# A change to a kernel

A Trainium2 kernel in raw Bass. Each change is traced through the code before it is run; then its result is given, and at the end why.

## The inputs

From the reference program:

~~~python
kernel_name = 'mk_gps_d2_gnn_r32_1842f0'
~~~

The reference program's inputs, by name, type and shape:

~~~text
x: float32 [625, 1024]
src: int32 [10625]
dst: int32 [10625]
edge_weight: float32 [10625]
L0_gnn_W: float32 [1024, 1024]
L0_mix_gamma1: float32 [1024]
L0_mix_beta1: float32 [1024]
L0_mix_wq: float32 [1024, 16, 64]
L0_mix_wk: float32 [1024, 16, 64]
L0_mix_wv: float32 [1024, 16, 64]
L0_mix_wo: float32 [16, 64, 1024]
L0_mix_w1: float32 [1024, 128]
L0_mix_b1: float32 [128]
L0_mix_w2: float32 [128, 1024]
L0_mix_b2: float32 [1024]
L0_ffn_gate_w: float32 [1024, 8]
L0_ffn_gate_up_w: float32 [8, 1024, 128]
L0_ffn_down_w: float32 [8, 64, 1024]
L1_gnn_rms_w: float32 [1024]
L1_gnn_W_down: float32 [1024, 256]
L1_gnn_Wl: float32 [256, 256]
L1_gnn_Wr: float32 [256, 256]
L1_gnn_att: float32 [4, 64]
L1_gnn_W_up: float32 [256, 1024]
L1_mix_Wq: float32 [1024, 1024]
L1_mix_Wk: float32 [1024, 1024]
L1_mix_Wv: float32 [1024, 1024]
L1_mix_Wo: float32 [1024, 1024]
L1_mix_bo: float32 [1024]
L1_mix_proj: float32 [266, 64]
L1_ffn_gate_w: float32 [16, 1024]
L1_ffn_We1: float32 [16, 511, 1024]
L1_ffn_be1: float32 [16, 511]
L1_ffn_We3: float32 [16, 511, 1024]
L1_ffn_be3: float32 [16, 511]
L1_ffn_We2: float32 [16, 1023, 512]
L1_ffn_be2: float32 [16, 1023]
L1_ffn_Ws1: float32 [1023, 1024]
L1_ffn_bs1: float32 [1023]
L1_ffn_Ws3: float32 [1023, 1024]
L1_ffn_bs3: float32 [1023]
L1_ffn_Ws2: float32 [1023, 1024]
L1_ffn_bs2: float32 [1023]
~~~

## The kernel

This version passes the check below. Parts that the changes do not touch are left out, as marked.

~~~python
from contextlib import ExitStack
import concourse.bass as bass
from concourse import mybir
F32 = mybir.dt.float32
BF16 = mybir.dt.bfloat16
F32R = mybir.dt.float32r
F16 = mybir.dt.float16
I32 = mybir.dt.int32
ACT = mybir.ActivationFunctionType
ALU = mybir.AluOpType
AX = mybir.AxisListType
P = 128
# ... lines 13 to 17 left out
HALF = 512
# ... lines 19 to 27 left out
BLK = 128
NBLK = (2 * N + NE1 * (BLK - 1)) // BLK
# ... lines 30 to 36 left out
    def mark(self, ins, by=1):
# ... lines 38 to 52 left out
class Ring:
    def __init__(self, banks, filled, emptied):
        self.banks, self.filled, self.emptied = banks, filled, emptied
        self.made = self.taken = 0
    def produce(self, pe):
        if self.made >= len(self.banks):
            pe.wait_ge(self.emptied, self.made - len(self.banks) + 1)
        self.made += 1
        return self.banks[(self.made - 1) % len(self.banks)]
    def consume(self, eng):
        self.taken += 1
        eng.wait_ge(self.filled, self.taken)
        return self.banks[(self.taken - 1) % len(self.banks)]
# ... lines 66 to 68 left out
class Weights:
# ... lines 70 to 85 left out
    def free(self, sem, value):
        self.freed.append((sem, value))
# ... lines 88 to 94 left out
def gps_kernel(nc, a, out):
    ctx = ExitStack()
    with ctx:
        def sem(name):
            return ctx.enter_context(nc.semaphore(name))
        def sb(name, shape, dt=F32, scope=ctx):
            return scope.enter_context(nc.sbuf_tensor(name, shape, dt))
# ... lines 102 to 113 left out
        token_d = dram("token_d", (AHEAD * BLK, 2), I32)
        routed_d = dram("routed_d", (2 * N + AHEAD * BLK, D))
# ... lines 116 to 126 left out
        banks = [ctx.enter_context(nc.psum_tensor(f"bank{i}", [P, HALF], F32)) for i in range(8)]
        d_filled, d_emptied = sem("d_filled"), sem("d_emptied")
        s_filled, s_emptied = sem("s_filled"), sem("s_emptied")
        dring = Ring(banks[0:4], d_filled, d_emptied)
        sring = Ring(banks[4:8], s_filled, s_emptied)
# ... lines 132 to 182 left out
        def dve_add_to_res(v, beside=None):
            for n, (t, cols, bank) in enumerate(rows_tiles(v)):
# ... lines 185 to 200 left out
        def pe_keep_busy(pe, n):
            sring.wait_empty(pe)
            for _ in range(n):
                pe.matmul(banks[7][:, 0:P], ones[:], ones[:], start=True, stop=True)
        def pe_transposes(pe, src, chunks=K):
            for k in range(chunks):
# ... lines 207 to 210 left out
                ins.then_inc(ring.filled, 1)
            for g in range(chunks // 4):
# ... lines 213 to 217 left out
                ins.then_inc(ring.filled, 1)
# ... lines 219 to 235 left out
        def pe_gemm_rows(pe, act_t, halves=2, chunks=K, beside=None):
            for h in range(halves):
                w = wt.take(pe)
                for t in range(T):
# ... lines 240 to 244 left out
                    if t == T - 1:
                        wt.free(dring.filled, dring.made)
                    if beside:
                        beside(h * T + t)
        def pe_gemm_cols(pe, act_t, halves=2, chunks=K, ring=dring):
            for h in range(halves):
                w = wt.take(pe)
                for m in range(4):
                    for at, n in TOKEN_PIECES:
# ... lines 254 to 257 left out
                        ins.then_inc(ring.filled, 1)
                wt.free(ring.filled, ring.made)
        def pe_gemm_slot(pe, act_t, chunks):
# ... lines 261 to 269 left out
            wt.free(dring.filled, dring.made)
# ... lines 271 to 334 left out
        with nc.Block() as block:
# ... lines 336 to 475 left out
            def _(v):
# ... lines 477 to 486 left out
                for n, (t, cols, bank) in enumerate(rows_tiles(v)):
# ... lines 488 to 492 left out
                for n, (m, cols, bank) in enumerate(cols_tiles(v)):
# ... lines 494 to 527 left out
            def _(s):
                def load_rows(c):
                    for k, row in enumerate((pid_d, a["edge_w"])):
# ... lines 531 to 584 left out
        with nc.Block() as block:
            @block.tensor
            def _(pe):
# ... lines 588 to 616 left out
                wt.free(dring.filled, dring.made)
# ... lines 618 to 732 left out
        with nc.Block() as block:
# ... lines 734 to 779 left out
            def _(s):
# ... lines 781 to 785 left out
                for t in range(T):
                    silu_done.mark(s.activation(sg[:, t, :].rearrange("r (e c) -> r e c", c=FF0),
                                                gu[:, t, :].rearrange("r (e c) -> r e c", c=2 * FF0)[:, :, 0:FF0],
                                                ACT.Silu))
# ... lines 790 to 809 left out
        with nc.Block() as block:
            @block.tensor
            def _(pe):
# ... lines 813 to 835 left out
                wt.free(dring.filled, dring.made)
# ... lines 837 to 991 left out
        with nc.Block() as block:
# ... lines 993 to 1019 left out
            def _(pe):
# ... lines 1021 to 1052 left out
                for u in range(UNITS + Q_LAG + 3):
                    h, t, p0 = u // T, u % T, DH * (u // T % 2)
                    if u < UNITS:
                        if u >= 1:
                            pe.wait_ge(hsem["k_exp"], u)
                        pe.matmul(banks[0][0:R, 0:M], k1_t[p0:p0 + DH, h // 2, tok(t)], proj[p0:p0 + DH, :],
                                  start=True, stop=True).then_inc(hsem["k_prod"], 1)
                    q = u - Q_LAG
                    if 0 <= q < UNITS:
# ... lines 1062 to 1064 left out
                        pe.matmul(banks[1 + q % 2][0:R, 0:M], q1_t[p0:p0 + DH, h // 2, tok(t)], proj[p0:p0 + DH, :],
                                  start=True, stop=True).then_inc(hsem["q_prod"], 1)
                    k = u - 1
                    if 0 <= k < UNITS:
# ... lines 1069 to 1073 left out
                        for c, (m0, m) in enumerate(CH):
                            ins = pe.matmul(banks[4 + h % 2][0:m, c * WIDE:(c + 1) * WIDE], kf[:, k % 2, m0:m0 + m],
# ... lines 1076 to 1079 left out
                    if 0 <= q < UNITS:
# ... lines 1081 to 1087 left out
                        for c, (m0, m) in enumerate(CH):
                            ins = pe.matmul(banks[6 + h % 2][0:R, at:at + 2 * (DH + 1)], qf_t[0:m, q % 2, c, :],
# ... lines 1090 to 1093 left out
                    if 0 <= q < UNITS:
# ... lines 1095 to 1099 left out
                        for c in range(3):
                            ins = pe.transpose(banks[3][0:MC, c * R:(c + 1) * R], qf[:, q % 2, c * MC:(c + 1) * MC],
# ... lines 1102 to 1136 left out
            def _(v):
# ... lines 1138 to 1153 left out
                for n, (t, cols, bank) in enumerate(rows_tiles(v)):
# ... lines 1155 to 1192 left out
                for u in range(UNITS + Q_LAG + 4):
                    q = u - Q_LAG
                    if 0 <= q < UNITS:
                        h, t = q // T, q % T
                        v.wait_ge(hsem["q_prod"], q + 1)
                        dve_step.mark(v.tensor_reduce(q_top[:, q % 2, 0:1], banks[1 + q % 2][0:R, 0:M], AX.X, ALU.max))
# ... lines 1199 to 1202 left out
                    if 0 <= q < UNITS and q % T == T - 1:
                        h = q // T
                        v.wait_ge(hsem["q_used"], q + 1)
                        rows_o = banks[6 + h % 2][0:R, 0:T * (DH + 1)].rearrange("r (t d) -> r t d", d=DH + 1)
# ... lines 1207 to 1212 left out
                    if 0 <= k < UNITS and k % T == T - 1:
# ... lines 1214 to 1217 left out
                        for c, (m0, m) in enumerate(CH):
                            ins = v.tensor_copy(context[0:m, h % 2, c, 0:DH + 1],
                                                banks[4 + h % 2][0:m, c * WIDE:c * WIDE + DH + 1])
# ... lines 1221 to 1248 left out
                for n, (t, cols, bank) in enumerate(rows_tiles(v)):
# ... lines 1250 to 1263 left out
            def _(s):
# ... lines 1265 to 1268 left out
                for side, buf in enumerate((q1_t, k1_t)):
# ... lines 1270 to 1275 left out
                for u in range(UNITS + Q_LAG + 2):
                    if u < UNITS:
# ... lines 1278 to 1281 left out
                        s.activation(kf[:, u % 2, :], banks[0][0:R, 0:M], ACT.Exp, bias=neg_k[:, t, h:h + 1])\
                            .then_inc(hsem["k_exp"], 1)
                    q = u - Q_LAG - 2
                    if 0 <= q < UNITS:
# ... lines 1286 to 1288 left out
                        turned = banks[3][0:MC, 0:3 * R].rearrange("p (c r) -> p c r", r=R)
# ... lines 1290 to 1296 left out
                    if 0 <= q < UNITS:
# ... lines 1298 to 1302 left out
                        s.activation(qf[:, q % 2, 0:M], banks[1 + q % 2][0:R, 0:M], ACT.Exp, bias=q_top[:, q % 2, 1:2])\
# ... lines 1304 to 1376 left out
        earlier = sb("earlier", [P, P], scope=s12)
        before = sb("before", [R, T + 1, NE1], scope=s12)
# ... lines 1379 to 1401 left out
        with nc.Block() as block:
            @block.tensor
            def _(pe):
# ... lines 1405 to 1410 left out
                for m in range(4 * 2):
# ... lines 1412 to 1420 left out
                    if m % 4 == 3:
                        wt.free(sring.filled, sring.made)
# ... lines 1423 to 1440 left out
            def _(v):
# ... lines 1442 to 1459 left out
                for n in range(1, -(-N // BLK)):
                    step(v.scalar_tensor_tensor(out=blocks[:], in0=count[:], scalar=float(n * BLK), in1=blocks[:],
# ... lines 1462 to 1469 left out
                step(v.scalar_tensor_tensor(out=pos[:], in0=blocks[:].unsqueeze(1).to_broadcast([R, T, NE1]),
                                            scalar=float(BLK), in1=pos[:], op0=ALU.mult, op1=ALU.add))
                for n, (scale, shift) in enumerate(((-1.0, FAR), (1.0, 1.0))):
# ... lines 1473 to 1490 left out
                for n, (m, cols, bank) in enumerate(cols_tiles(v)):
# ... lines 1492 to 1505 left out
            def _(s):
# ... lines 1507 to 1509 left out
                for m in range(K):
                    for at, n in TOKEN_PIECES:
                        bank = sring.consume(s)
                        s.activation(hid_t[:, m, at:at + n], bank[:, 0:n], ACT.Silu, bias=bs13[:, 0, m:m + 1])\
# ... lines 1514 to 1520 left out
            def _(pool):
                pool_rank(pool, r1, NE1)
                pool_step.mark(pool.memset(earlier[:], 0.0))
                pool_step.mark(pool.memset(no_node[:, :, 0], 0))
                pool_step.mark(pool.memset(sq_sum[:], 0.0))
                after(pool, pool_step)
                ffn_consts.mark(pool.affine_select(out=earlier[:], in_=earlier[:], compare_op=ALU.is_ge, fill=1.0,
                                                   base=0, pattern=[[-1, P]], channel_multiplier=1))
                for n in range(2):
                    for place in range(2):
                        ffn_consts.mark(pool.iota(node_id[:, n, :, place], [[R, T]], base=n * place * N,
                                                  channel_multiplier=1))
                ffn_consts.mark(pool.iota(no_node[:, :, 1], [[1, AHEAD]], base=2 * N, channel_multiplier=AHEAD))
                ffn_consts.mark(pool.iota(blk_i[:], [[1, AHEAD]], base=0, channel_multiplier=0))
                after(pool, ffn_consts)
                pool.dma_start(token_d.rearrange("(p j) o -> p (j o)", p=BLK),
                               no_node[:].rearrange("p j o -> p (j o)")).then_inc(tokens_out, 16)
                pool.wait_ge(slots_made, 1)
                pool.wait_ge(tokens_out, 16)
                after(pool, ffn_consts)
                for n in range(2):
                    for t in range(T):
                        pool.indirect_dma_start(
                            out=token_d, out_offset=bass.IndirectOffsetOnAxis(ap=slot_i[:, n, t:t + 1], axis=0),
                            in_=node_id[:, n, t, :], in_offset=None).then_inc(tokens_out, 16)
                n = 0
                for m in range(K):
                    for at, cols in TOKEN_PIECES:
                        n += 1
                        pool.wait_ge(units_made, n)
                        pool_step.mark(pool.tensor_tensor(hid_sq[:, at:at + cols], hid_t[:, m, at:at + cols],
                                                          hid_t[:, m, at:at + cols], ALU.mult))
                        after(pool, pool_step)
                        pool.tensor_tensor(sq_sum[:, at:at + cols], sq_sum[:, at:at + cols],
                                           hid_sq[:, at:at + cols], ALU.add).then_inc(squares_made, 1)
                        pool.wait_ge(squares_made, n)
                pool.wait_ge(tokens_out, 16 * (2 * T + 1))
                pool.dma_start(node_of[:], token_d.rearrange("(j p) o -> p j o", p=BLK),
                               allow_slow_non_contiguous=True).then_inc(nodes_in, 16)
                pool.wait_ge(nodes_in, 16)
            @block.sync
            def _(sp):
                sp.dma_start(gate16[:], a["gate16"]).then_inc(ffn_in, 16)
                sp.dma_start(bs13[:, 0, :], a["L1_bs1"]).then_inc(ffn_in, 16)
                sp.dma_start(bs13[:, 1, :], a["L1_bs3"]).then_inc(ffn_in, 16)
                sp.dma_start(bs2_b[:], a["L1_bs2"].to_broadcast([R, D])).then_inc(ffn_in, 16)
                sp.wait_ge(normed.sem, normed.n)
                sp.dma_start(xn3_d.rearrange("(t p) d -> p t d", p=R), shared[:]).then_inc(xn3_out, 16)
                wt.issue(sp)
                sp.wait_ge(slots_made, 1)
                for j in range(2):
                    expert = sp.value_load(expert_i[0:1, j:j + 1], min_val=0, max_val=NE1 - 1)
                    for m in range(3):
                        sp.wait_ge(*wt.freed[len(wt.sources) - SLOTS_W + 3 * j + m])
                        load_expert(sp, expert, m, 3 * j + m)
        s12.close()
        s13 = scope()
        picked = sb("picked", [P, 2, D], scope=s13)
        picked_t = sb("picked_t", [P, 2, K, BLK], scope=s13)
        gate_t = sb("gate_t", [P, 2, 4, BLK], scope=s13)
        unit_t = sb("unit_t", [P, 2, 4, BLK], scope=s13)
        unit_sq = sb("unit_sq", [P, 4, BLK], scope=s13)
        row_sq = sb("row_sq", [P, BLK], scope=s13)
        unit_step = sem("unit_step")
        index_of = sb("index_of", [P, 2], I32, scope=s13)
        place_of = sb("place_of", [P, 2], I32, scope=s13)
        place_ready, gather_ready = sem("place_ready"), sem("gather_ready")
        unit_sum = sb("unit_sum", [1, 2, BLK], scope=s13)
        b13 = sb("b13", [P, 2, 8], scope=s13)
        b2_b = sb("b2_b", [P, 2, D], scope=s13)
        out_rows = sb("out_rows", [P, 2, D], scope=s13)
        squares = sb("squares", [R, D], scope=s13)
        products = sb("products", [R, D], scope=s13)
        small = sb("small", [R, 24, T], scope=s13)
        picks = wring[:].rearrange("p s c -> p (s c)")[0:R, 0:2 * T * D].rearrange("r (n t d) -> r n t d", n=2, t=T)
        picks_in = [sem(f"picks_in_{t}") for t in range(T)]
        squared_rows, rooted = Steps(sem("squared_rows")), Steps(sem("rooted"))
        to_root, tail = Steps(sem("to_root")), Steps(sem("tail"))
        scales_made, first_scaled, second_added = sem("scales_made"), sem("first_scaled"), sem("second_added")
        blocks_done, z_made, res_done, out_in = sem("blocks_done"), sem("z_made"), sem("res_done"), sem("out_in")
# ... lines 1601 to 1607 stand in the diff
        stored = [sem("stored_0"), sem("stored_1")]
        (ta_filled, tb_filled, picked_made, g_filled, u_filled, gates_made, hidden_made, hidden_squared,
         sums_filled, sums_clipped, units_timed, o_filled, o_made) = (sem("routed_" + n) for n in (
             "ta_filled", "tb_filled", "picked_made", "g_filled", "u_filled", "gates_made", "hidden_made",
             "hidden_squared", "sums_filled", "sums_clipped", "units_timed", "o_filled", "o_made"))
        bias_rows = a["expert_b13"].rearrange("(e p) c -> e p c", p=P)
        with nc.Block() as block:
            def pair_loop(eng, body):
                pairs = eng.value_load(pairs_i[0:1, 0:1], min_val=1, max_val=PAIRS)
                body(0, 0, 0, True)
                body(1, 0, 1, True)
                with eng.Fori(1, PAIRS) as i:
                    with eng.If(pairs > i):
                        body(2 * i, i, 0, False)
                        body(2 * i + 1, i, 1, False)
                return pairs
            def load_biases(s, j, parity):
                expert = s.value_load(expert_i[0:1, bass.ds(j, 1)], min_val=0, max_val=NE1 - 1)
                s.dma_start(b13[:, parity, :], bias_rows[bass.ds(expert, 1), :, :]
                            .rearrange("e p c -> (e p) c")).then_inc(biases_in[parity], 16)
                s.dma_start(b2_b[:, parity, :], a["expert_b2"][bass.ds(expert, 1), :].to_broadcast([P, D]))\
                    .then_inc(biases_in[parity], 16)
            @block.tensor
            def _(pe):
                pe_wait_evacuated(pe)
                def transposes(s):
                    for bank, k0, filled in ((bank_ta, 0, ta_filled), (bank_tb, 4, tb_filled)):
                        for k in range(4):
                            ins = pe.transpose(bank[:, k * BLK:(k + 1) * BLK], picked[:, s, (k0 + k) * P:(k0 + k + 1) * P],
                                               ident[:])
# ... lines 1638 to 1660 stand in the diff
                                .then_inc(sums_filled, 1)
                        if c == 0:
                            pe.wait_ge(units_timed, j + 1)
                        for h, bank in enumerate((bank_o0, bank_o1)):
                            ins = pe.matmul(bank[:], unit_t[:, s, c, :], w[:, c * D + h * HALF:c * D + (h + 1) * HALF],
                                            start=(c == 1), stop=(c == 0))
                            if c == 0:
                                ins.then_inc(o_filled, 1)
                pe.wait_ge(picked_in[0], 16)
                transposes(0)
                pair_loop(pe, routed)
                for t in range(T - 1):
                    pe.wait_ge(second_added, t + 1)
                    for h in range(2):
                        cols = slice(h * HALF, (h + 1) * HALF)
                        pe.matmul(banks[2 * t + h][0:R, :], ident[0:R, 0:R], picks[:, 0, t, cols],
                                  start=True, stop=False)
                        ins = pe.matmul(banks[2 * t + h][0:R, :], ident[0:R, 0:R], shared[:, t, cols],
                                        start=False, stop=True)
                    ins.then_inc(z_made, 1)
            @block.vector
            def _(v):
                def evac():
                    return bank_tb[:].rearrange("p (k n) -> p k n", n=BLK)
# ... lines 1685 to 1698 stand in the diff
                        v.wait_ge(sums_filled, j)
                    v.tensor_reduce(row_sq[:], unit_sq[:].rearrange("p c n -> p n c"), AX.X, ALU.add)\
                        .then_inc(hidden_squared, 1)
                    v.wait_ge(tb_filled, j + 2)
                    v.tensor_copy(picked_t[:, 1 - s, 4:8, :], evac()).then_inc(picked_made, 1)
                    v.wait_ge(sums_filled, j + 1)
                    v.tensor_scalar(unit_sum[:, s, :], bank_time[0:1, 0:BLK], 1.0, 1e-6, ALU.add, ALU.max)\
                        .then_inc(sums_clipped, 1)
                    if not first:
                        v.wait_ge(stored[s], 16 * i)
                    for h, bank in enumerate((bank_o0, bank_o1)):
                        v.wait_ge(o_filled, 2 * j + 1 + h)
                        cols = slice(h * HALF, (h + 1) * HALF)
                        v.tensor_tensor(out_rows[:, s, cols], bank[:], b2_b[:, s, cols], ALU.add).then_inc(o_made, 1)
                def step(ins):
                    tail.mark(ins)
                    after(v, tail)
                def root_of(dst, value, halves):
                    v.sem_inc(to_root.sem, 1)
                    to_root.n += 1
                    v.wait_ge(rooted.sem, to_root.n)
                    step(v.reciprocal(halves, dst))
                    step(v.scalar_tensor_tensor(out=halves, in0=value, scalar=0.5, in1=halves, op0=ALU.mult, op1=ALU.mult))
                    step(v.scalar_tensor_tensor(out=dst, in0=dst, scalar=0.5, in1=halves, op0=ALU.mult, op1=ALU.add))
                def inverse_norm(inner):
                    step(v.tensor_scalar(small[:, E, :], inner, 1e-6, None, ALU.max))
                    root_of(small[:, ROOT, :], small[:, E, :], small[:, HALVES.start, :])
                    step(v.reciprocal(small[:, INV, :], small[:, ROOT, :]))
                def tiny(out, in0, in1, op):
                    step(v.tensor_tensor(out, in0, in1, op))
                def fused(out, in0, scalar, in1, op0, op1):
                    step(v.scalar_tensor_tensor(out=out, in0=in0, scalar=scalar, in1=in1, op0=op0, op1=op1))
                pair_loop(v, routed)
                w = w_pick
                t1, t2, t3 = (small[:, TIMES.start + n, :] for n in range(3))
                tmp = [small[:, TMP.start + n, :] for n in range(3)]
                inv, y0 = small[:, INV, :], small[:, Y0, :]
                for t in range(T):
                    v.wait_ge(picks_in[t], 32)
                    tail.mark(v.tensor_tensor_reduce(products[:], picks[:, 0, t, :], picks[:, 1, t, :], 1.0, 0.0,
                                                     ALU.mult, ALU.add, small[:, DOT.start, t:t + 1]))
                    after(v, tail)
                v.wait_ge(squared_rows.sem, 3 * T)
                step(v.tensor_scalar(small[:, S, :], small[:, S, :], 1.0, 1e-6, ALU.add, ALU.max))
                root_of(small[:, TIMES, :], small[:, S, :], small[:, HALVES, :])
                tiny(small[:, WT, :], w[:], small[:, TIMES.start:TIMES.start + 2, :], ALU.mult)
                step(v.tensor_copy(shared[:, :, 0], t3))
                fused(tmp[0], t1, 2.0, w[:, 0, :], ALU.mult, ALU.add)
                tiny(tmp[0], tmp[0], w[:, 0, :], ALU.mult)
                step(v.tensor_scalar(tmp[0], tmp[0], 1.0, None, ALU.add))
                inverse_norm(tmp[0])
                tiny(small[:, A, :], w[:, 0, :], inv, ALU.mult)
                fused(y0, small[:, WT.start, :], 1.0, inv, ALU.add, ALU.mult)
                tiny(tmp[0], y0, t2, ALU.mult)
                tiny(tmp[1], small[:, A, :], small[:, DOT.start, :], ALU.mult)
                tiny(tmp[0], tmp[0], tmp[1], ALU.subtract)
                fused(tmp[0], tmp[0], 2.0, w[:, 1, :], ALU.mult, ALU.add)
                tiny(tmp[0], tmp[0], w[:, 1, :], ALU.mult)
                step(v.tensor_scalar(tmp[0], tmp[0], 1.0, None, ALU.add))
                inverse_norm(tmp[0])
                tiny(small[:, C.start, :], small[:, A, :], inv, ALU.mult)
                v.sem_inc(scales_made, 1)
                tiny(small[:, C.start + 1, :], w[:, 1, :], inv, ALU.mult)
                tiny(y0, y0, small[:, WT.start + 1, :], ALU.add)
                tiny(y0, y0, inv, ALU.mult)
                for t in range(T):
                    v.wait_ge(first_scaled, t + 1)
                    step(v.scalar_tensor_tensor(out=picks[:, 0, t, :], in0=picks[:, 1, t, :],
                                                scalar=small[:, C.start + 1, t:t + 1], in1=picks[:, 0, t, :],
                                                op0=ALU.mult, op1=ALU.add))
                    tail.mark(v.tensor_tensor_reduce(products[:, 1:], picks[:, 0, t, 1:], shared[:, t, 1:], 1.0, 0.0,
                                                     ALU.mult, ALU.add, small[:, DOT.start + 1, t:t + 1]))
                    step(v.tensor_copy(picks[:, 0, t, 0:1], y0[:, t:t + 1]))
                    v.sem_inc(second_added, 1)
                tail.mark(v.tensor_tensor(picks[:, 1, T - 1, :], picks[:, 0, T - 1, :], shared[:, T - 1, :], ALU.add))
                tiny(tmp[0], y0, t3, ALU.mult)
                tiny(tmp[0], tmp[0], small[:, DOT.start + 1, :], ALU.subtract)
                step(v.tensor_scalar(tmp[0], tmp[0], 2.0, 2.0, ALU.mult, ALU.add))
                inverse_norm(tmp[0])
                for t in range(T - 1):
                    v.wait_ge(z_made, t + 1)
                    for h in range(2):
                        cols = slice(h * HALF, (h + 1) * HALF)
                        ins = v.scalar_tensor_tensor(out=res[:, t, cols], in0=banks[2 * t + h][0:R, :],
                                                     scalar=inv[:, t:t + 1], in1=res[:, t, cols],
                                                     op0=ALU.mult, op1=ALU.add)
                    ins.then_inc(res_done, 1)
                v.scalar_tensor_tensor(out=res[:, T - 1, :], in0=picks[:, 1, T - 1, :], scalar=inv[:, T - 1:T],
                                       in1=res[:, T - 1, :], op0=ALU.mult, op1=ALU.add).then_inc(res_done, 1)
            @block.scalar
            def _(s):
                def evac():
                    return bank_ta[:].rearrange("p (k n) -> p k n", n=BLK)
                load_biases(s, 0, 0)
                load_biases(s, 1, 1)
                def square(row, n, t):
                    if squared_rows.n:
                        after(s, squared_rows)
                    squared_rows.mark(s.activation(squares[:], row, ACT.Square, accum_out=small[:, n, t:t + 1]))
                for t in range(T):
                    square(shared[:, t, :], 2, t)
                s.wait_ge(ta_filled, 1)
                s.activation(picked_t[:, 0, 0:4, :], evac(), ACT.Copy).then_inc(picked_made, 1)
# ... lines 1802 to 1809 stand in the diff
                    s.activation(picked_t[:, 1 - p, 0:4, :], evac(), ACT.Copy).then_inc(picked_made, 1)
                    s.wait_ge(sums_clipped, j + 1)
                    s.activation(unit_t[0:1, p, 0, :], unit_sum[:, p, :], ACT.Sqrt).then_inc(units_timed, 1)
                    s.wait_ge(o_made, 2 * j + 2)
                    load_biases(s, j + 2, p)
                pair_loop(s, routed)
                for t in range(T):
                    s.wait_ge(picks_in[t], 32)
                    for n in range(2):
                        square(picks[:, n, t, :], n, t)
                s.wait_ge(to_root.sem, 1)
                rooted.mark(s.activation(small[:, TIMES, :], small[:, S, :], ACT.Sqrt))
                for n in range(2, 5):
                    if n == 4:
                        s.wait_ge(scales_made, 1)
                        for t in range(T):
                            s.activation(picks[:, 0, t, :], picks[:, 0, t, :], ACT.Copy,
                                         scale=small[:, C.start, t:t + 1]).then_inc(first_scaled, 1)
                    s.wait_ge(to_root.sem, n)
                    rooted.mark(s.activation(small[:, ROOT, :], small[:, E, :], ACT.Sqrt))
            @block.gpsimd
            def _(pool):
                def gather(j, s, index):
                    pool.indirect_dma_start(out=picked[:, s, :], out_offset=None, in_=xn3_d,
                                            in_offset=bass.IndirectOffsetOnAxis(ap=index, axis=0))\
                        .then_inc(picked_in[s], 16)
                def routed(j, i, s, first):
                    pool.wait_ge(ta_filled, j + 1)
                    pool.wait_ge(tb_filled, j + 1)
                    pool.wait_ge(nodes_in, 16)
                    pool.tensor_copy(index_of[:, s:s + 1], node_of[:, bass.ds(j + 2, 1), 0]).then_inc(index_copied, 1)
                    if not first:
                        pool.wait_ge(stored[s], 16 * i)
                    pool.tensor_copy(place_of[:, s:s + 1], node_of[:, bass.ds(j, 1), 1]).then_inc(index_copied, 1)
                    pool.wait_ge(index_copied, 2 * j + 2)
                    pool.sem_inc(gather_ready, 1)
                    gather(j + 2, s, index_of[:, s:s + 1])
                    pool.wait_ge(o_made, 2 * j + 2)
                    pool.sem_inc(place_ready, 1)
                    pool.indirect_dma_start(out=routed_d,
                                            out_offset=bass.IndirectOffsetOnAxis(ap=place_of[:, s:s + 1], axis=0),
                                            in_=out_rows[:, s, :], in_offset=None).then_inc(stored[s], 16)
                pool.wait_ge(xn3_out, 16)
                for j in range(2):
                    gather(j, j, node_of[:, j, 0:1])
                pairs = pair_loop(pool, routed)
                for p in range(2):
                    pool.wait_ge(stored[p], pairs * 16)
                    pool.wait_ge(biases_in[p], pairs * 32 + 32)
                    pool.wait_ge(picked_in[p], pairs * 16 + 16)
            @block.sync
            def _(sp):
                def routed(j, i, s, first):
# ... lines 1863 to 1869 stand in the diff
                pairs = pair_loop(sp, routed)
                for p in range(2):
                    sp.wait_ge(stored[p], pairs * 16)
                    sp.sem_inc(blocks_done, 1)
                sp.wait_ge(blocks_done, 2)
                by_token = routed_d[0:2 * N, :].rearrange("(n t p) d -> t p n d", n=2, t=T)
                for t in range(T):
                    for r0, n in ((0, 112), (112, R - 112)):
                        sp.dma_start(picks[r0:r0 + n, :, t, :], by_token[t, r0:r0 + n]).then_inc(picks_in[t], 16)
                for t in range(T):
                    sp.wait_ge(res_done, t + 1)
                    for r0, n in ((0, 112), (112, R - 112)):
                        sp.dma_start(out[t * R + r0:t * R + r0 + n, :], res[r0:r0 + n, t, :]).then_inc(out_in, 16)
                sp.wait_ge(out_in, 32 * T)
        s13.close()
def _slot_rows(w, chunks):
    k, n = w.shape
    return w.reshape(chunks, P, n // HALF, HALF).transpose(2, 1, 0, 3).reshape(n // HALF, P, chunks * HALF)
def _chunked(w):
    k, n = w.shape
    return w.reshape(k // P, P, n).transpose(1, 0, 2).reshape(P, -1)
def _columns(v):
    return v.reshape(-1, P).T
def arrays_of(x, src, dst, edge_weight, **w):
    import numpy as np
    w = {k: np.asarray(v) for k, v in w.items()}
    z = np.zeros
    f = np.float32
    r = {}
    r["x"] = np.asarray(x)
    r["src"] = np.asarray(src).reshape(R, EB)
    r["dst"] = np.asarray(dst).reshape(R, EB)
    r["src_rows"], r["dst_rows"] = r["src"].T, r["dst"].T
    r["edge_w"] = np.asarray(edge_weight).reshape(R, EB).T.reshape(1, EDGES)
    r["L0_W"] = _slot_rows(w["L0_gnn_W"], K)
    for n in ("wq", "wk", "wv", "wo"):
        r[f"L0_{n}"] = _slot_rows(w[f"L0_mix_{n}"].reshape(D, D), K)
    r["L0_mlp"] = np.concatenate([_chunked(w["L0_mix_w1"]), w["L0_mix_w2"]], 1)
    r["gb"] = np.stack([_columns(w["L0_mix_gamma1"]), _columns(w["L0_mix_beta1"]), _columns(w["L1_gnn_rms_w"])], 1)
    r["gate8"] = np.concatenate([_chunked(w["L0_ffn_gate_w"]), z((P, GATE_W - NE0), f)], 1)
    r["gate16"] = np.concatenate([_chunked(w["L1_ffn_gate_w"].T), z((P, GATE_W - NE1), f)], 1)
    r["proj"] = np.concatenate([w["L1_mix_proj"].T] * 2, 0)
    r["L0_b1"] = w["L0_mix_b1"].reshape(P, 1)
    r["L0_b2"] = w["L0_mix_b2"].reshape(1, D)
    r["L0_gate_up"] = _slot_rows(w["L0_ffn_gate_up_w"].transpose(1, 0, 2).reshape(D, D), K)
    r["L0_down"] = _chunked(w["L0_ffn_down_w"].reshape(NE0 * FF0, D))
    r["L1_gnn_in"] = np.concatenate([_chunked(w["L1_gnn_W_down"]), _chunked(w["L1_gnn_Wl"]), _chunked(w["L1_gnn_Wr"])], 1)
    r["att"] = w["L1_gnn_att"].reshape(1, HID)
    r["L1_W_up"] = _chunked(w["L1_gnn_W_up"])
    for n in ("Wq", "Wk", "Wv", "Wo"):
        r[f"L1_{n}"] = _slot_rows(w[f"L1_mix_{n}"], K)
    r["L1_bo"] = w["L1_mix_bo"].reshape(1, D)
    for n in ("Ws1", "Ws3"):
        r[f"L1_{n}"] = _slot_rows(np.concatenate([z((1, D), f), w[f"L1_ffn_{n}"]], 0).T, K)
        b = w[f"L1_ffn_b{n[1:]}"]
        r[f"L1_b{n[1:]}"] = _columns(np.concatenate([z(1, f), b]))
    r["L1_Ws2"] = _slot_rows(np.concatenate([z((1, D), f), w["L1_ffn_Ws2"]], 0).T, K)
    r["L1_bs2"] = np.concatenate([z(1, f), w["L1_ffn_bs2"]]).reshape(1, D)
    e1 = np.concatenate([z((NE1, 1, D), f), w["L1_ffn_We1"]], 1).transpose(0, 2, 1)
    e3 = np.concatenate([z((NE1, 1, D), f), w["L1_ffn_We3"]], 1).transpose(0, 2, 1)
    e2 = np.concatenate([z((NE1, 1, INTER), f), w["L1_ffn_We2"]], 1).transpose(0, 2, 1)
    slots = [e.reshape(NE1, -1, P, e.shape[2]).transpose(0, 2, 1, 3).reshape(NE1, P, 4096) for e in (e1, e3, e2)]
    r["experts"] = np.stack(slots, 1).reshape(NE1 * 3 * P, 4096)
    b1 = np.concatenate([z((NE1, 1), f), w["L1_ffn_be1"]], 1).reshape(NE1, 4, P).transpose(0, 2, 1)
    b3 = np.concatenate([z((NE1, 1), f), w["L1_ffn_be3"]], 1).reshape(NE1, 4, P).transpose(0, 2, 1)
    r["expert_b13"] = np.concatenate([b1, b3], 2).reshape(NE1 * P, 8)
    r["expert_b2"] = np.concatenate([z((NE1, 1), f), w["L1_ffn_be2"]], 1)
    return {k: np.ascontiguousarray(v) for k, v in r.items()}
def kernel(**inputs):
    import concourse.bacc as bacc
    from concourse.bass_utils import run_bass_kernel_spmd
    arrays = {f"in_{k}": v for k, v in arrays_of(**inputs).items()}
    nc = bacc.Bacc("TRN2", target_bir_lowering=False, num_devices=1)
    args = {k[3:]: nc.dram_tensor(k, v.shape, mybir.dt.from_np(v.dtype), kind="ExternalInput").ap()
            for k, v in arrays.items()}
    result = nc.dram_tensor("result", (N, D), F32, kind="ExternalOutput").ap()
    gps_kernel(nc, args, result)
    r = run_bass_kernel_spmd(nc, [arrays], core_ids=[0])
    return r.results[0]["result"]
~~~

## The check

Each version is built for the chip and then run in the instruction-level simulator with its race detector on. The run must end, and the outputs must be finite and agree with the reference within bounds. A version can fail by a data race, a semaphore race, a deadlock, NaN or inf, wrong values, a read of memory that it has not written, or a refusal by the build. The simulator fills memory that was never written with NaN and refuses most reads of bytes that still belong to an earlier tile.

## Change 1, to the kernel above

~~~diff
--- before.py
+++ after.py
@@ -1601,7 +1601,10 @@
         S, TIMES, WT, DOT, E, ROOT, INV, A, Y0, C, TMP, HALVES = (
             slice(0, 3), slice(3, 6), slice(6, 8), slice(8, 10), 10, 11, 12, 13, 14, slice(15, 17), slice(17, 20),
             slice(20, 23))
-        bank_g, bank_u, bank_ta, bank_tb, bank_time, bank_o0, bank_o1 = banks[0:7]
+        bank_g, bank_u, bank_ta, bank_tb, bank_time, bank_o0, bank_o1, bank_u2 = banks
+        CHUNK_ORDER = (1, 2, 3, 0)
+        def up_part(n):
+            return (bank_u, bank_u2)[n // 2][:, n % 2 * BLK:(n % 2 + 1) * BLK]
         picked_in = [sem("picked_in_0"), sem("picked_in_1")]
         biases_in = [sem("biases_in_0"), sem("biases_in_1")]
         index_copied = sem("index_copied")
@@ -1638,23 +1641,27 @@
                         ins.then_inc(filled, 1)
                 def routed(j, i, s, first):
                     pe.wait_ge(picked_made, 2 * j + 2)
-                    for m, (bank, filled) in enumerate(((bank_g, g_filled), (bank_u, u_filled))):
+                    for m in range(2):
                         pe.wait_ge(wt.loaded[3 * s + m], 16 * i + 16 * (SLOT_LOADS[3 * s + m] + 1))
                         w = wring[:, 3 * s + m, :]
-                        for c in range(4):
+                        for n, c in enumerate(CHUNK_ORDER):
                             for k in range(K):
-                                ins = pe.matmul(bank[:, c * BLK:(c + 1) * BLK],
+                                ins = pe.matmul(up_part(n) if m else bank_g[:, n * BLK:(n + 1) * BLK],
                                                 w[:, k * HALF + c * P:k * HALF + (c + 1) * P], picked_t[:, s, k, :],
                                                 start=(k == 0), stop=(k == K - 1))
-                        ins.then_inc(filled, 1)
+                            if m and n % 2:
+                                ins.then_inc(u_filled, 1)
+                        if m == 0:
+                            ins.then_inc(g_filled, 1)
                     pe.wait_ge(picked_in[1 - s], 16 * i + 16 * (s + 1))
                     transposes(1 - s)
                     pe.wait_ge(wt.loaded[3 * s + 2], 16 * i + 16 * (SLOT_LOADS[3 * s + 2] + 1))
                     w = wring[:, 3 * s + 2, :]
                     if not (first and s == 0):
                         pe.wait_ge(o_made, 2 * j)
-                    pe.wait_ge(hidden_made, j + 1)
-                    for c in (1, 2, 3, 0):
+                    for n, c in enumerate(CHUNK_ORDER):
+                        if n % 2 == 0:
+                            pe.wait_ge(hidden_made, 2 * j + n // 2 + 1)
                         if c == 3:
                             pe.wait_ge(hidden_squared, j + 1)
                             pe.matmul(bank_time[0:1, 0:BLK], ones[:, 0:1], row_sq[:], start=True, stop=True)\
@@ -1685,14 +1692,16 @@
                 v.wait_ge(tb_filled, 1)
                 v.tensor_copy(picked_t[:, 0, 4:8, :], evac()).then_inc(picked_made, 1)
                 def routed(j, i, s, first):
-                    v.wait_ge(u_filled, j + 1)
                     v.wait_ge(gates_made, j + 1)
-                    for c in range(4):
-                        ins = v.scalar_tensor_tensor(out=unit_t[:, s, c, :], in0=bank_u[:, c * BLK:(c + 1) * BLK],
+                    for n, c in enumerate(CHUNK_ORDER):
+                        if n % 2 == 0:
+                            v.wait_ge(u_filled, 2 * j + n // 2 + 1)
+                        ins = v.scalar_tensor_tensor(out=unit_t[:, s, c, :], in0=up_part(n),
                                                      scalar=b13[:, s, 4 + c:5 + c], in1=gate_t[:, s, c, :],
                                                      op0=ALU.add, op1=ALU.mult)
-                    ins.then_inc(hidden_made, 1)
-                    v.wait_ge(hidden_made, j + 1)
+                        if n % 2:
+                            ins.then_inc(hidden_made, 1)
+                    v.wait_ge(hidden_made, 2 * j + 2)
                     v.tensor_tensor(unit_sq[:], unit_t[:, s, :, :], unit_t[:, s, :, :], ALU.mult).then_inc(unit_step, 1)
                     v.wait_ge(unit_step, j + 1)
                     if not (first and s == 0):
@@ -1802,8 +1811,8 @@
                 def routed(j, i, p, first):
                     s.wait_ge(biases_in[p], 32 * i + 32)
                     s.wait_ge(g_filled, j + 1)
-                    for c in range(4):
-                        ins = s.activation(gate_t[:, p, c, :], bank_g[:, c * BLK:(c + 1) * BLK], ACT.Silu,
+                    for n, c in enumerate(CHUNK_ORDER):
+                        ins = s.activation(gate_t[:, p, c, :], bank_g[:, n * BLK:(n + 1) * BLK], ACT.Silu,
                                            bias=b13[:, p, c:c + 1])
                     ins.then_inc(gates_made, 1)
                     s.wait_ge(ta_filled, j + 2)
@@ -1863,7 +1872,7 @@
                     if first:
                         return
                     expert = sp.value_load(expert_i[0:1, bass.ds(j, 1)], min_val=0, max_val=NE1 - 1)
-                    for m, (used, value) in enumerate(((g_filled, j - 1), (u_filled, j - 1), (o_filled, 2 * j - 2))):
+                    for m, (used, value) in enumerate(((g_filled, j - 1), (u_filled, 2 * j - 2), (o_filled, 2 * j - 2))):
                         sp.wait_ge(used, value)
                         sp.wait_ge(slots_made, 1)
                         load_expert(sp, expert, m, 3 * s + m)
~~~

### Trace

1. The hunks, in order.
- H1: names `banks[7]` as `bank_u2`; adds `CHUNK_ORDER = (1, 2, 3, 0)` and `up_part(n)`.
- H2, PE: gate chunk c goes to column block n of `bank_g`, up chunk c to `up_part(n)`; `u_filled` rises at n=1 and n=3; the `hidden_made` wait splits into waits at n=0 and n=2.
- H3, DVE: the `u_filled` wait moves into the loop at n=0 and n=2; reads `up_part(n)`; `hidden_made` rises at n=1 and n=3; own wait becomes `2 * j + 2`.
- H4, ACT: reads `bank_g` block n into `gate_t[:, p, c, :]`.
- H5, SP: the `u_filled` value becomes `2 * j - 2`.

2. H1, legality and indices. `banks` holds 8 tensors and 8 names unpack it. `up_part`: n=0 gives `bank_u[:, 0:128]`, n=1 `bank_u[:, 128:256]`, n=2 `bank_u2[:, 0:128]`, n=3 `bank_u2[:, 128:256]`, since `n % 2 * BLK` parses as `(n % 2) * BLK`. All lie inside `[P, 512]`. No new allocation. The matmul writes fp32 PSUM; the DVE instruction has one PSUM tensor input, its scalar and `in1` being SBUF.

3. Values. PE at position n uses weight columns `k * HALF + c * P`, so block n holds chunk c. ACT reads block n of `bank_g` with bias `b13[:, p, c]` into `gate_t[:, p, c, :]`. DVE reads `up_part(n)` with bias `4 + c` and `gate_t[:, s, c, :]` into `unit_t[:, s, c, :]`. For n=0: c=1, gate block 0:128, bias 1 and 5, `unit_t` chunk 1. For n=3: c=0, gate block 384:512, bias 0 and 4. Writer and readers agree.

4. Accumulation bits. Does a second `start` in one bank spoil the first group? The Trainium skill, "PSUM — Partial Sum Buffer", states that the first-matmul flag clears bits over the bank, not data. Group n=0 finishes k=0..K-1 before n=1 starts, so no open group loses its bits, and its data stays readable.

5. First use of `bank_u2`. Who touched `banks[7]` before? It belongs to `sring` in the previous block, read by ACT after `sring.consume(s)`. PE opens this block with `pe_wait_evacuated(pe)`, whose body is left out. `bank_time`, `bank_o0`, `bank_o1` are `banks[4:7]` of the same ring, and `wait_empty` is a method of the ring as a whole (`sring.wait_empty(pe)`). Also the first write of `bank_u2` follows `pe.wait_ge(picked_made, 2)`, which needs ACT's copy in this block, issued on ACT's FIFO after its reads of the ring. In the tail, `banks[2 * t + h]` is written after `pe.wait_ge(second_added, t + 1)`, which DVE raises after `step` waits behind the whole loop. The first DVE read of `bank_u2` follows `u_filled >= 2`, raised by the n=3 writer.

6. `u_filled` counts. Only PE raises it, twice per block, on the last matmul of n=1 and n=3 (`ins` after the k loop). The Trainium skill, "TensorE: Matmul & The Clock Gate", states that matmuls start and finish in program order. j=0: DVE waits 1 then 2; j=1: 3 then 4; j=5: 11 then 12; last j=2·pairs−1: 2j+1, 2j+2, equal to the total 4·pairs. Bank collision? After value 2j+1 DVE reads `bank_u` while PE writes only `bank_u2`, then `bank_ta`, `bank_tb`; both blocks of `bank_u` are complete. After 2j+2 both blocks of `bank_u2` are complete. The two engines are never on one bank.

7. Overwrite of the up banks by block j+1. PE waits `hidden_made >= 2j+1` at n=0 and `>= 2j+2` at n=2 of block j, before any matmul of j+1. Value 2j+2 is raised by the DVE instruction at n=3, the last reader of `bank_u2`, behind the readers of `bank_u` on the strict FIFO queue. j=0 waits 1, 2; j=1 waits 3, 4. Both banks are released by the n=2 wait.

8. `bank_g` overwrite. ACT's four reads end in `gates_made` j+1. DVE waits `v.wait_ge(gates_made, j + 1)` before n=0, raises `hidden_made`, PE waits for it, then writes `bank_g` for j+1. The chain holds. `g_filled` still rises once per block on the last gate matmul (`if m == 0`), matching `s.wait_ge(g_filled, j + 1)`.

9. `unit_t` reads by PE. n=0 (c=1) and n=1 (c=2) follow `hidden_made >= 2j+1`, raised on DVE n=1, which writes chunk 2 after chunk 1. n=2 (c=3) follows 2j+2, covering chunks 3 and 0. c=0 additionally waits `units_timed`. `start=(c == 1)`, `stop=(c == 0)` still fall first and last. DVE's own read for `unit_sq` waits `2 * j + 2`, the same-engine read-after-write guard. ACT's Sqrt write to `unit_t[0:1, p, 0, :]` follows `sums_clipped`, raised by DVE after that square and reduce. Overwriting `unit_t[:, s]` at block j+2 follows `u_filled >= 2j+5`, from matmuls later in PE order than block j's readers. `gate_t[:, p]` at j+2 follows `g_filled` j+3, after PE's `hidden_made` wait of j.

10. `b13` visibility. DVE reads it after `gates_made`, and ACT waited `biases_in[p]` first. The reload `load_biases(s, j + 2, p)` follows `o_made >= 2j+2`, raised by DVE after its `b13` reads. Unchanged in effect.

11. H5. SP at block j refills slot `3 * s + 1`, last read by block j−2. That block's final up matmul raises `u_filled` to 2(j−2)+2 = 2j−2. j=2: 2; j=3: 4; j=7: 12. The value matches exactly; the halfway value 2j−3 would have been short.

12. Other users of the recounted semaphores. `u_filled` is waited on by DVE and SP, `hidden_made` by PE and DVE, all updated; both are created in this scope, and Pool's printed body names neither. Each has one incrementing engine, so each value has one source.

13. Deadlock? PE block j: up matmuls, `picked_in[1 - s]`, transposes, `o_made >= 2j`, `hidden_made` 2j+1. DVE needs `gates_made` j+1 and `u_filled` 2j+1, 2j+2, all raised from matmuls before PE's waits. At n=2 PE waits `hidden_made` 2j+2, then `hidden_squared` j+1; DVE reaches these needing only `sums_filled >= j`, raised in block j−1. ACT's gates for j follow `o_made >= 2j` from DVE's block j−1. SP's wait 2j−2 is met two blocks earlier. No cycle forms.

14. Weighing. No fault follows from the printed lines. The riskiest new access is DVE reading `bank_u` while PE still runs up matmuls; it is closed by `(bank_u, bank_u2)[n // 2]` with `v.wait_ge(u_filled, 2 * j + n // 2 + 1)`. Next is the slot refill, closed by `(u_filled, 2 * j - 2)`. The version should pass.

Verdict before the run: it passes the check (chance of passing: 90 in 100).

### Result

The version passed the check. It also gave the right result on a Trainium2 chip.

## Why change 1 passed

A near version failed with a data race:

~~~text
PsumBankConflict: PSUM bank conflict (core 0): Activation READ(bank0) and the earlier PE WRITE(bank0) both use PSUM bank 0, partitions 0-31, and nothing orders them: the earlier instruction is PE instruction #3453 and engine Activation is only synchronized with PE instructions through #3444.
Prior Instruction I-10119 :  PE Matmult out=[dt.float32@bank0_set+384:[[512, 128], [1, 128]]] in=[dt.float32@picked_t_set:[[2048, 128], [1, 128]], dt.float32@wring_set+384:[[24576, 128], [1, 128]]] start_tensor_calc=True stop_tensor_calc=False tile_size=(128, 128) tile_position=(0, 0) 
[cut]
~~~

From that version to this one (the hunks that bear on the fault; 3 others are left out):

~~~diff
--- before.py
+++ after.py
@@ -1602,5 +1602,8 @@
             slice(0, 3), slice(3, 6), slice(6, 8), slice(8, 10), 10, 11, 12, 13, 14, slice(15, 17), slice(17, 20),
             slice(20, 23))
-        bank_g, bank_u, bank_ta, bank_tb, bank_time, bank_o0, bank_o1 = banks[0:7]
+        bank_g, bank_u, bank_ta, bank_tb, bank_time, bank_o0, bank_o1, bank_u2 = banks
+        CHUNK_ORDER = (1, 2, 3, 0)
+        def up_part(n):
+            return (bank_u, bank_u2)[n // 2][:, n % 2 * BLK:(n % 2 + 1) * BLK]
         picked_in = [sem("picked_in_0"), sem("picked_in_1")]
         biases_in = [sem("biases_in_0"), sem("biases_in_1")]
@@ -1640,13 +1642,16 @@
                 def routed(j, i, s, first):
                     pe.wait_ge(picked_made, 2 * j + 2)
-                    for m, (bank, filled) in enumerate(((bank_g, g_filled), (bank_u, u_filled))):
+                    for m in range(2):
                         pe.wait_ge(wt.loaded[3 * s + m], 16 * i + 16 * (SLOT_LOADS[3 * s + m] + 1))
                         w = wring[:, 3 * s + m, :]
-                        for c in CHUNK_ORDER:
+                        for n, c in enumerate(CHUNK_ORDER):
                             for k in range(K):
-                                ins = pe.matmul(bank[:, c * BLK:(c + 1) * BLK],
+                                ins = pe.matmul(up_part(n) if m else bank_g[:, n * BLK:(n + 1) * BLK],
                                                 w[:, k * HALF + c * P:k * HALF + (c + 1) * P], picked_t[:, s, k, :],
                                                 start=(k == 0), stop=(k == K - 1))
-                            ins.then_inc(filled, 1)
+                            if m and n % 2:
+                                ins.then_inc(u_filled, 1)
+                        if m == 0:
+                            ins.then_inc(g_filled, 1)
                     pe.wait_ge(picked_in[1 - s], 16 * i + 16 * (s + 1))
                     transposes(1 - s)
@@ -1689,9 +1695,12 @@
                     v.wait_ge(gates_made, j + 1)
                     for n, c in enumerate(CHUNK_ORDER):
-                        v.wait_ge(u_filled, 4 * j + n + 1)
-                        v.scalar_tensor_tensor(out=unit_t[:, s, c, :], in0=bank_u[:, c * BLK:(c + 1) * BLK],
-                                               scalar=b13[:, s, 4 + c:5 + c], in1=gate_t[:, s, c, :],
-                                               op0=ALU.add, op1=ALU.mult).then_inc(hidden_made, 1)
-                    v.wait_ge(hidden_made, 4 * j + 4)
+                        if n % 2 == 0:
+                            v.wait_ge(u_filled, 2 * j + n // 2 + 1)
+                        ins = v.scalar_tensor_tensor(out=unit_t[:, s, c, :], in0=up_part(n),
+                                                     scalar=b13[:, s, 4 + c:5 + c], in1=gate_t[:, s, c, :],
+                                                     op0=ALU.add, op1=ALU.mult)
+                        if n % 2:
+                            ins.then_inc(hidden_made, 1)
+                    v.wait_ge(hidden_made, 2 * j + 2)
                     v.tensor_tensor(unit_sq[:], unit_t[:, s, :, :], unit_t[:, s, :, :], ALU.mult).then_inc(unit_step, 1)
                     v.wait_ge(unit_step, j + 1)
@@ -1802,7 +1811,7 @@
                 def routed(j, i, p, first):
                     s.wait_ge(biases_in[p], 32 * i + 32)
+                    s.wait_ge(g_filled, j + 1)
                     for n, c in enumerate(CHUNK_ORDER):
-                        s.wait_ge(g_filled, 4 * j + n + 1)
-                        ins = s.activation(gate_t[:, p, c, :], bank_g[:, c * BLK:(c + 1) * BLK], ACT.Silu,
+                        ins = s.activation(gate_t[:, p, c, :], bank_g[:, n * BLK:(n + 1) * BLK], ACT.Silu,
                                            bias=b13[:, p, c:c + 1])
                     ins.then_inc(gates_made, 1)
~~~

The place most exposed was a PSUM bank read by ACT or DVE while PE still writes other columns of it. The Trainium skill, "PSUM — Partial Sum Buffer", gives the rule: two engines on one bank and quadrant at once collide even at disjoint columns, so the guard goes by bank, not by address.

The near version raised `filled` after every chunk, and ACT waited only `s.wait_ge(g_filled, 4 * j + n + 1)`. For j=0, n=0 that value is met after chunk 1 (columns 128:256), while PE still writes chunks 2, 3 and 0 into `bank_g`, which is `banks[0]`. The message names an Activation read of bank0 against a PE `Matmult` at `bank0_set+384` with `start_tensor_calc=True`: the first matmul of chunk 3. ACT's waits for n=0 and n=1 do not cover it.

This version raises `g_filled` once, under `if m == 0:`, after all four groups, and ACT waits `s.wait_ge(g_filled, j + 1)` before its loop. The finer handoff out of PSUM is kept only for the up products, where `up_part(n)` puts n=0,1 in `bank_u` and n=2,3 in `bank_u2`, and `u_filled` rises under `if m and n % 2` once a bank is complete. The near version's per-chunk `u_filled` waits on the single `bank_u` likely hold the same conflict (not run).

The trace in hindsight. Steps 6 and 8 decided it: step 6 showed DVE reads `bank_u` only after value 2j+1, while PE writes `bank_u2`; step 8 showed `g_filled` "still rises once per block on the last gate matmul", the line whose per-chunk form failed in the near version. Step 14 ranked the `bank_u` read as riskiest; the near run failed on `bank_g`, under the same bank rule.

Step 5 rested partly on the left-out body of `pe_wait_evacuated` and on the earlier use of `banks[7]`. The pass with the race detector on settles that doubt for the simulator, and the chip run gave the right result.

To carry over. When a PE-to-ACT or PE-to-DVE handoff out of PSUM is split into finer semaphore steps, check that each wait value is raised only after every matmul into that bank for the round has finished; disjoint columns of one bank do not separate the engines.
